# A change to a kernel

A Trainium2 kernel in raw Bass. Each change is traced through the code before it is run; then its result is given, and at the end why.

## The inputs

From the reference program:

~~~python
kernel_name = 'mk_decoder_preln_d1_seqx_r8_e332f2'
~~~

The reference program's inputs, by name, type and shape:

~~~text
x: float32 [64, 128, 128]
ctx_768: float32 [64, 77, 96]
L0_attn_attention_mask: int32 [8, 512]
L0_attn_Wq: float32 [128, 128]
L0_attn_bq: float32 [128]
L0_attn_Wk: float32 [128, 128]
L0_attn_bk: float32 [128]
L0_attn_Wv: float32 [128, 128]
L0_attn_bv: float32 [128]
L0_attn_Wd: float32 [128, 128]
L0_attn_bd: float32 [128]
L0_attn_gamma: float32 [128]
L0_attn_beta: float32 [128]
L0_xattn_Wq: float32 [128, 128]
L0_xattn_bq: float32 [128]
L0_xattn_Wk: float32 [96, 128]
L0_xattn_bk: float32 [128]
L0_xattn_Wv: float32 [96, 128]
L0_xattn_bv: float32 [128]
L0_xattn_Wo: float32 [128, 128]
L0_xattn_bo: float32 [128]
L0_ffn_router_w: float32 [8, 128]
L0_ffn_w1: float32 [8, 128, 512]
L0_ffn_w2: float32 [8, 512, 128]
~~~

## The kernel

This version passes the check below. Parts that the changes do not touch are left out, as marked.

~~~python
from contextlib import ExitStack
import concourse.bass as bass
from concourse import mybir
F32 = mybir.dt.float32
I32 = mybir.dt.int32
U32 = mybir.dt.uint32
ALU = mybir.AluOpType
ACT = mybir.ActivationFunctionType
AX = mybir.AxisListType
ds = bass.ds
P = 128
NB = 64
T = 4
NG = NB // T
NH, HD = 16, 8
HG = 4
NK, CK = 77, 96
E, F = 8, 512
# ... lines 19 to 22 left out
EMPTY = NREG * REG
NTILE = NB + E
ROW = P + 3
BIG = float(1 << 20)
CLAMP = 10000.0
SCALE = HD ** -0.5
EPS = 1e-5
EPS_ATTN, EPS_ATTN_LN = 1e-6, 1e-12
# ... lines 31 to 41 stand in the diff
    at = [n for n, _ in USES].index(name)
    bank = at % 2
    mine = [s for n, s in USES[bank::2]]
    if isinstance(i, int):
        before = sum(min(max(i - LAG[s], 0), NG) for s in mine)
    else:
        before = i * len(mine) - sum(LAG[s] for s in mine)
    return bank, before + sum(1 for n, s in USES[bank:at:2] if runs(s, i))
def decoder_layer(nc, x, ctxT, wA, wC, wr, w1, w2, vrow, vcol, out, expert_rows, y_rows):
    with ExitStack() as ctx:
        def sb(name, shape, dt=F32):
            return ctx.enter_context(nc.sbuf_tensor(name, shape, dt))
        def sem(name):
            return ctx.enter_context(nc.semaphore(name))
        wA_s = sb("wA_s", [P, 6, P])
        wC_s = sb("wC_s", [CK, 2, P])
        wr_s = sb("wr_s", [P, E])
        w1_s = sb("w1_s", [P, E * F])
        w2_s = sb("w2_s", [P, E * FC * P])
        vb = sb("vb", [P, NV, P])
        vc = sb("vc", [P, NV])
        ident = sb("ident", [P, P])
        ones = sb("ones", [P, P])
# ... lines 65 to 70 stand in the diff
        bo_all = sb("bo_all", [P, P])
        tok_i = sb("tok_i", [P, NB], I32)
        e_i = sb("e_i", [P, 3, 2, E], I32)
# ... lines 74 to 80 stand in the diff
        mv = sb("mv", [P, T, 2])
        rs = sb("rs", [P, T])
        xn = sb("xn", [P, T, P])
        xb = sb("xb", [P, T, P])
        xbeta = sb("xbeta", [P, T, P])
        xnT = sb("xnT", [P, T * P])
# ... lines 87 to 101 stand in the diff
        hmv = sb("hmv", [P, T, 2])
        hrs = sb("hrs", [P, T])
# ... lines 104 to 109 left out
        xn2 = sb("xn2", [P, T, P])
        xn2T = sb("xn2T", [P, T * P])
# ... lines 112 to 124 stand in the diff
        mv3 = sb("mv3", [P, T, 2])
        rs3 = sb("rs3", [P, T])
        row = sb("row", [P, T, ROW])
        xn3T = sb("xn3T", [P, T * P])
        lg = sb("lg", [P, T, E])
        top = sb("top", [P, 2, T])
        hot = sb("hot", [P, T, 2, E])
# ... lines 132 to 137 left out
        carry = sb("carry", [P, T + 1, 2 * E])
        tot = sb("tot", [P, T, 2 * E])
        pos = sb("pos", [P, T, 2 * E])
# ... lines 141 to 160 left out
        hid = sb("hid", [P, 2, F])
# ... lines 162 to 169 stand in the diff
        weights_in, ffn_in, x_in, ctx_in = sem("weights_in"), sem("ffn_in"), sem("x_in"), sem("ctx_in")
        consts, zeroed, hmask_ready = sem("consts"), sem("zeroed"), sem("hmask_ready")
        vcopied, bo_filled, bo_ready = sem("vcopied"), sem("bo_filled"), sem("bo_ready")
        cleared = sem("cleared")
        filled = [sem(f"filled{m}") for m in range(2)]
        freed = [sem(f"freed{m}") for m in range(2)]
        stats, moments, rs_part, rs_ready = sem("stats"), sem("moments"), sem("rs_part"), sem("rs_ready")
# ... lines 177 to 183 stand in the diff
        stats2, moments2, rs2_part, rs2_ready = sem("stats2"), sem("moments2"), sem("rs2_part"), sem("rs2_ready")
        xn2_ready = sem("xn2_ready")
        kblk_ready, scored = sem("kblk_ready"), sem("scored")
        m_raw, m_clipped, z_ready, z_clipped, p_ready = (sem("m_raw"), sem("m_clipped"), sem("z_ready"),
                                                         sem("z_clipped"), sem("p_ready"))
        pt_filled, pt_freed, rd_ready = sem("pt_filled"), sem("pt_freed"), sem("rd_ready")
        stats3, moments3, rs3_part, rs3_ready = sem("stats3"), sem("moments3"), sem("rs3_part"), sem("rs3_ready")
        xn3_ready, chosen, placed, eg_ready, sent = (sem("xn3_ready"), sem("chosen"), sem("placed"),
                                                     sem("eg_ready"), sem("sent"))
        table_steps, tails_known, tails_in = sem("table_steps"), sem("tails_known"), sem("tails_in")
        tab_ready, tabT_filled, tables_ready = sem("tab_ready"), sem("tabT_filled"), sem("tables_ready")
        xt_in, xt_used, meta_ready, xtT_ready, h_filled, hid_ready, hT_filled, hT_ready, y_filled, ys_ready, \
            y_sent = ([sem(f"{name}{m}") for m in range(4)] for name in (
                "xt_in", "xt_used", "meta_ready", "xtT_ready", "h_filled", "hid_ready", "hT_filled", "hT_ready",
# ... lines 198 to 204 stand in the diff
            ap = ap.unsqueeze(axis)
            shape = list(ap.shape)
            shape[axis] = n
            return ap.broadcast_to(shape)
        def group(t, g):
            return t[:, ds(g * T, T), :] if not isinstance(g, int) else t[:, g * T:(g + 1) * T, :]
        def wait_apart(eng, sem, count):
            if not isinstance(count, int):
                count = eng.to_reg(count)
# ... lines 214 to 224 stand in the diff
            sp.wait_ge(sent, NG * T * 2 * 16)
            for r in range(NREG):
                at = sp.value_load(tail_i[0:1, r:r + 1], min_val=0, max_val=EMPTY - P)
                sp.dma_start(expert_rows[ds(at, P), :], tail[:]).then_inc(tails_in, 16)
# ... lines 229 to 359 left out
            def step(ins):
                ins.then_inc(table_steps, 1)
                done[0] += 1
                dve.wait_ge(table_steps, done[0])
# ... lines 364 to 423 left out
        def _(pe):
# ... lines 425 to 428 left out
            def begin(name, i):
                m, u = use_of(name, i)
                if not (isinstance(u, int) and u == 0):
                    pe.wait_ge(freed[m], u)
                return bank[m], filled[m]
# ... lines 434 to 444 left out
            def weights_by_values(g, b, i):
                n = g * T + b
                pe.wait_ge(p_ready, n + 1)
                def transposes(c):
                    if not (isinstance(n, int) and n == 0 and c < 2):
                        pe.wait_ge(pt_freed, n * 4 + c - 1)
                    for h in range(HG):
                        at = (c * HG + h) * NK
                        ins = pe.transpose(PT[c % 2][0:NK, h * P:(h + 1) * P], z[:, b % 2, at:at + NK], ident[:])
                    ins.then_inc(pt_filled, 1)
# ... lines 455 to 472 stand in the diff
                for b in range(T):
                    ins = pe.transpose(dst[:, b * P:(b + 1) * P], src(b), ident[:])
                ins.then_inc(done, 1)
            def part(ap):
                return lambda b: ap[:, b * P:(b + 1) * P]
# ... lines 478 to 558 stand in the diff
            ffn_tensor(pe)
        @block.sync
        def _(sp):
            sp.dma_start(vb[:], vrow.unsqueeze(0).broadcast_to([P, NV, P])).then_inc(weights_in, 16)
# ... lines 563 to 566 left out
            def load_x(g):
                if not (isinstance(g, int) and g == 0):
                    sp.wait_ge(x_in, g * 16)
                src = x[ds(g * T, T)] if not isinstance(g, int) else x[g * T:(g + 1) * T]
                sp.dma_start(group(xs, g), src.rearrange("b s h -> s b h")).then_inc(x_in, 16)
# ... lines 572 to 578 stand in the diff
            load_x(0)
            load_ctx(0)
            load_x(1)
            sp.dma_start(w1_s[:], w1).then_inc(ffn_in, 16)
            sp.dma_start(w2_s[:], w2).then_inc(ffn_in, 16)
            load_ctx(1)
            with sp.Fori(2, NG) as g:
                load_x(g)
                load_ctx(g)
            write_tails(sp)
            ffn_load(sp)
            load_y(sp)
        @block.scalar
# ... lines 592 to 598 stand in the diff
            act.wait_ge(weights_in, 80)
            act.mul(bq2s[:], vc[:, V_BQ2:V_BQ2 + 1], SCALE).then_inc(vcopied, 1)
            act.wait_ge(consts, 1)
            act.activation(bv2c[:], ones[:], ACT.Copy, scale=vc[:, V_BV2:V_BV2 + 1]).then_inc(vcopied, 1)
            act.wait_ge(vcopied, 2)
            def empty(dst, name, i, cols=512, rows=P, **kw):
                b, n = use_of(name, i)
                act.wait_ge(filled[b], n + 1)
                if kw:
# ... lines 608 to 662 stand in the diff
        @block.gpsimd
        def _(pool):
            pool.memset(ones[:], 1.0).then_inc(consts, 1)
# ... lines 666 to 672 left out
            pool.iota(tok_i[:], pattern=[[P, NB]], base=0, channel_multiplier=1)
            pool.iota(e_i[:, 0], pattern=[[E * REG, 2], [REG, E]], base=-1, channel_multiplier=0)
# ... lines 675 to 682 stand in the diff
                               pattern=[[-1, P]], channel_multiplier=1)
            pool.affine_select(out=before[:], in_=before[:], compare_op=ALU.is_ge, fill=0.0, base=0,
# ... lines 685 to 693 left out
            def inverse_root(dst, variance, eps, moments, part, ready, g):
                wait_apart(pool, moments, g * T + T)
                pool.tensor_scalar(dst[:], variance, eps, None, ALU.add).then_inc(part, 1)
# ... lines 697 to 743 stand in the diff
                    pool.tensor_tensor(hg[:], hn[:], bc(vb[:, V_GAMMA], 1, T), ALU.mult).then_inc(hg_ready, 1)
# ... lines 745 to 750 stand in the diff
                        for k in range(2):
                            pool.indirect_dma_start(
                                out=expert_rows, out_offset=bass.IndirectOffsetOnAxis(
# ... lines 754 to 759 stand in the diff
        def _(dve):
# ... lines 761 to 766 stand in the diff
                for b in range(T):
                    dve.bn_stats(st[:, b, :], src(b)).then_inc(sem_stats, 1)
                for b in range(T):
                    wait_apart(dve, sem_stats, g * T + b + 1)
                    dve.bn_aggr(mv[:, b, :], st[:, b, :]).then_inc(sem_moments, 1)
            def normal(dst, src, mv, rs, rs_ready, ready, g):
                dve.wait_ge(rs_ready, g + 1)
                for b in range(T):
                    dve.tensor_scalar(dst(b), src(b), mv[:, b, 0:1], rs[:, b:b + 1], ALU.subtract, ALU.mult)\
                       .then_inc(ready, 1)
            def tile_of(g):
                return lambda b: (xs[:, g * T + b, :] if isinstance(g, int)
                                  else xs[:, ds(g * T + b, 1), :].rearrange("p a h -> p (a h)"))
            def softmax_shift(g, b):
                n = g * T + b
                for half in range(2):
# ... lines 783 to 793 left out
                    for q in range(2):
                        c = (2 * half + q) * HG * NK
                        dve.scalar_tensor_tensor(
                            out=z[:, b % 2, c:c + HG * NK].rearrange("p (h k) -> p h k", k=NK),
# ... lines 798 to 812 stand in the diff
                    ins.then_inc(chosen, 1)
                    done[0] += 1
                def settle():
                    dve.wait_ge(chosen, g * CHOOSE + done[0])
# ... lines 817 to 840 left out
            def place(g, i):
                done = [0]
                def step(ins):
                    ins.then_inc(placed, 1)
# ... lines 845 to 850 stand in the diff
                step(dve.reciprocal(row[:, :, P + 1], eg1[:]))
                settle()
# ... lines 853 to 869 stand in the diff
                step(dve.tensor_tensor(pick[:, 1].rearrange("p (b k) e -> p b (k e)", k=2),
                                       hot[:].rearrange("p b k e -> p b (k e)"),
# ... lines 872 to 876 left out
                step(dve.tensor_tensor(slot_f[:], sel[:, 0], sel[:, 1], ALU.add))
                settle()
# ... lines 879 to 895 stand in the diff
                    dve.wait_ge(x1_kept, gr + 1)
                    dve.tensor_tensor(group(xs, gr), bank[m][:].rearrange("p (b h) -> p b h", b=T),
# ... lines 898 to 970 stand in the diff
            combine(dve)
# ... lines 972 to 999 left out
~~~

## The check

Each version is built for the chip and then run in the instruction-level simulator with its race detector on. The run must end, and the outputs must be finite and agree with the reference within bounds. A version can fail by a data race, a semaphore race, a deadlock, NaN or inf, wrong values, a read of memory that it has not written, or a refusal by the build. The simulator fills memory that was never written with NaN and refuses most reads of bytes that still belong to an earlier tile. The race detector takes semaphore waits and drains, with what follows from them, as order. Queue order serves between TensorE's matmuls and transposes, except in the row-tile case below; on another engine it does not order a compute instruction's write after an earlier compute instruction's read, whatever the distance. It also counts as data races, when nothing orders them, two engines on one PSUM bank and 32-partition quadrant, reads included; two matmuls from different row tiles of one tiling mode into one bank and quadrant; and two Pool instructions in which different Q7 cores both read or both write the same 16 partitions, the cores being counted from each operand's start partition. A wait on an engine's compute instruction covers its earlier compute instructions. Most reads of SBUF or PSUM bytes last written under another tensor's name are refused, padding included.

## Change 1, to the kernel above

~~~diff
--- before.py
+++ after.py
@@ -31,11 +31,12 @@
 V_BQ, V_BK, V_BV, V_BD, V_GAMMA, V_BETA, V_BQ2, V_BK2, V_BV2, V_BO2 = range(10)
 NV = 10
 W_Q, W_K, W_V, W_D, W_Q2, W_O2 = range(6)
-USES = [("q2T", "X"), ("k2T", "X"), ("v2", "X"), ("aoT", "R"), ("xnT", "L"), ("x2", "R"),
-        ("pv0", "X"), ("q", "L"), ("k", "L"), ("v", "L"), ("pv1", "X"), ("xn3T", "R"),
-        ("kv", "L"), ("ksum", "L"), ("pv2", "X"), ("num", "L"), ("den", "L"), ("logits", "R"),
-        ("pv3", "X"), ("hs", "L"), ("rank", "R"), ("xn2T", "L")]
-LAG = {"L": 0, "X": 1, "R": 2}
+USES = [("xnT", "L"), ("aoT", "R"), ("q", "L"), ("kp0", "L"), ("kp1", "L"), ("x2", "R"),
+        ("kv0", "L"), ("kv1", "L"), ("pv0", "X"), ("nd0", "L"), ("pvT0", "X"), ("nd1", "L"),
+        ("cT", "L"), ("pv1", "X"), ("hs", "L"), ("pvT1", "X"),
+        ("xn3T", "R"), ("pv2", "X"), ("xn2T", "L"), ("pvT2", "X"), ("logits", "R"), ("q2T", "L"), ("k2T", "L"),
+        ("pv3", "X"), ("v2", "L"), ("pvT3", "X"), ("rank", "R"), ("count", "R")]
+LAG = {"N": -1, "L": 0, "X": 1, "R": 2}
 def runs(stage, i):
     return not isinstance(i, int) or 0 <= i - LAG[stage] < NG
 def use_of(name, i):
@@ -65,6 +66,7 @@
         before = sb("before", [P, P])
         bmask = sb("bmask", [P, P])
         hmask = sb("hmask", [P, HG])
+        hmask16 = sb("hmask16", [P, NH])
         expo = sb("expo", [P, T])
         bq2s = sb("bq2s", [P, 1])
         bv2c = sb("bv2c", [P, P])
@@ -74,7 +76,7 @@
         e_f = sb("e_f", [P, 3, 2, E])
         j_i = sb("j_i", [P, 1], I32)
         j_f = sb("j_f", [P, 1])
-        zeros = sb("zeros", [P, 2048])
+        zeros = sb("zeros", [P, 1024])
         tail = sb("tail", [P, ROW])
         xs = sb("xs", [P, NB, P])
         st = sb("st", [P, T, 6])
@@ -87,15 +89,13 @@
         eq = sb("eq", [P, T * P])
         rq = sb("rq", [P, T * P])
         qT = sb("qT", [P, T * P])
-        kb = sb("kb", [P, T, P])
+        kvb = sb("kvb", [P, T, 2 * P + 1])
         ek = sb("ek", [P, T, P])
         rk = sb("rk", [P, T, P])
         kk = sb("kk", [P, T, P])
-        vv = sb("vv", [P, T, P])
-        kvm = sb("kvm", [P, T, P])
-        ks = sb("ks", [P, T])
-        ksm = sb("ksm", [P, T, P])
-        rden = sb("rden", [P, T * P])
+        kvm = sb("kvm", [P, T, P + NH])
+        rdn = sb("rdn", [P, T, NH])
+        cx = sb("cx", [P, T, P])
         cT = sb("cT", [P, T * P])
         hs = sb("hs", [P, T, P])
         hst = sb("hst", [P, T, 6])
@@ -112,13 +112,14 @@
         cg = sb("cg", [CK, T * NK])
         q2 = sb("q2", [P, T * P])
         k2 = sb("k2", [P, T * NK])
-        v2 = sb("v2", [NK, T, NH, HD + 1])
+        v2 = sb("v2", [NK, T, NH, 64])
+        pvs = sb("pvs", [P, 2, 2 * P])
         kblk = sb("kblk", [P, T, HG, NK])
         mraw = sb("mraw", [P, 2, NH // 2])
         mclip = sb("mclip", [P, 2, NH // 2])
         z = sb("z", [P, 2, NH * NK])
         pT = sb("pT", [NK, 2, NH * P])
-        rd = sb("rd", [P, NH])
+        rd = sb("rd", [P, HG, HG])
         ao = sb("ao", [P, T, P])
         aoT = sb("aoT", [P, T * P])
         st3 = sb("st3", [P, T, 6])
@@ -162,8 +163,8 @@
         hT = sb("hT", [P, 2, F])
         ys = sb("ys", [P, 4, P])
         yt = sb("yt", [P, 4, 1], U32)
-        yb = sb("yb", [P, 2, 2, T, P])
-        ob = sb("ob", [P, 2, T, P])
+        yb = w1_s[:, 0:4 * T * P].rearrange("p (s k b h) -> p s k b h", s=2, k=2, b=T)
+        ob = w1_s[:, 4 * T * P:6 * T * P].rearrange("p (s b h) -> p s b h", s=2, b=T)
         bank = [ctx.enter_context(nc.psum_tensor(f"bank{m}", [P, 512], F32)) for m in range(2)]
         S = ctx.enter_context(nc.psum_tensor("S", [P, HG, 512], F32))
         PT = [ctx.enter_context(nc.psum_tensor(f"PT{m}", [P, 512], F32)) for m in range(2)]
@@ -177,7 +178,7 @@
         xn_ready, xb_ready, xbeta_ready = sem("xn_ready"), sem("xb_ready"), sem("xbeta_ready")
         eq_ready, qT_ready = sem("eq_ready"), sem("qT_ready")
         ek_ready, rk_ready, kk_ready = sem("ek_ready"), sem("rk_ready"), sem("kk_ready")
-        ksm_ready = sem("ksm_ready")
+        kvm_ready, rdn_ready = sem("kvm_ready"), sem("rdn_ready")
         hstats, hmoments, hrs_part, hrs_ready = sem("hstats"), sem("hmoments"), sem("hrs_part"), sem("hrs_ready")
         hn_ready, hg_part, hg_ready, x1_ready, x1_kept = (sem("hn_ready"), sem("hg_part"), sem("hg_ready"),
                                                           sem("x1_ready"), sem("x1_kept"))
@@ -198,7 +199,7 @@
                 "y_filled", "ys_ready", "y_sent"))
         y_in, y_added, out_ready, out_stored = ([sem(f"{name}{m}") for m in range(2)] for name in (
             "y_in", "y_added", "out_ready", "out_stored"))
-        CLEARS = 2 * NB * P // (P * 16) + 1
+        CLEARS = 2 * NB * P // (P * 8) + 1
         block = ctx.enter_context(nc.Block())
         CHOOSE, PLACE = 12, 16
         def bc(ap, axis, n):
@@ -214,11 +215,11 @@
             eng.wait_ge(consts, 5)
             eng.wait_ge(sem, count)
         def iterations(eng, body):
-            for i in (0, 1):
+            for i in range(3):
                 body(i)
-            with eng.Fori(2, NG) as i:
+            with eng.Fori(3, NG - 1) as i:
                 body(i)
-            for i in (NG, NG + 1):
+            for i in range(NG - 1, NG + 2):
                 body(i)
         def write_tails(sp):
             sp.wait_ge(tails_known, 1)
@@ -455,18 +456,28 @@
                 transposes(0)
                 transposes(1)
                 pv, done = begin(f"pv{b}", i)
-                for c in range(4):
-                    pe.wait_ge(pt_freed, n * 4 + c + 1)
-                    for h in range(c * HG, c * HG + HG):
-                        ins = pe.matmul(pv[:, h * (HD + 1):(h + 1) * (HD + 1)], pT[:, b % 2, h * P:(h + 1) * P],
-                                        v2[:, b, h, :], start=True, stop=True)
-                    if c < 2:
-                        transposes(c + 2)
+                for q in range(HG):
+                    pe.wait_ge(pt_freed, n * 4 + q + 1)
+                    at = slice(64 * (q % 2), 64 * (q % 2) + 64)
+                    for j in range(HG):
+                        h = q * HG + j
+                        ins = pe.matmul(pv[at, (q // 2) * P:(q // 2 + 1) * P], v2[:, b, h, :],
+                                        pT[:, b % 2, h * P:(h + 1) * P], start=(j == 0), stop=(j == HG - 1))
+                    if q < 2:
+                        transposes(q + 2)
                 ins.then_inc(done, 1)
-            def each_tile(name, i, lhsT, rhs, width=P):
+            def output_T(g, b, i):
+                m, u = use_of(f"pv{b}", i)
+                pe.wait_ge(freed[m], u + 1)
+                dst, done = begin(f"pvT{b}", i)
+                for half in range(2):
+                    ins = pe.transpose(dst[:, half * P:(half + 1) * P], pvs[:, b % 2, half * P:(half + 1) * P],
+                                       ident[:])
+                ins.then_inc(done, 1)
+            def each_tile(name, i, lhsT, rhs, width=P, tiles=range(T)):
                 dst, done = begin(name, i)
-                for b in range(T):
-                    ins = pe.matmul(dst[:, b * width:(b + 1) * width], lhsT(b), rhs(b), start=True, stop=True)
+                for n, b in enumerate(tiles):
+                    ins = pe.matmul(dst[:, n * width:(n + 1) * width], lhsT(b), rhs(b), start=True, stop=True)
                 ins.then_inc(done, 1)
             def transpose_tiles(name, i, src):
                 dst, done = begin(name, i)
@@ -478,81 +489,103 @@
             def body(i):
                 L, X, R = runs("L", i), runs("X", i), runs("R", i)
                 gx, gr = i - 1, i - 2
-                if X:
-                    m, u = use_of("xn2T", i - 1)
+                if L:
+                    pe.wait_ge(xn_ready, i * T + T)
+                    transpose_tiles("xnT", i, lambda b: xn[:, b, :])
+                if X:
+                    scores(gx, 0)
+                if R:
+                    transpose_tiles("aoT", i, lambda b: ao[:, b, :])
+                if L:
+                    m, u = use_of("xnT", i)
+                    pe.wait_ge(freed[m], u + 1)
+                    dst, done = begin("q", i)
+                    pe.matmul(dst[:], wA_s[:, W_Q], xnT[:], start=True, stop=True).then_inc(done, 1)
+                    for half in range(2):
+                        each_tile(f"kp{half}", i, part(xnT),
+                                  lambda b: wA_s[:, W_K:W_V + 1].rearrange("p a h -> p (a h)"),
+                                  width=2 * P, tiles=range(2 * half, 2 * half + 2))
+                if R:
+                    m, u = use_of("aoT", i)
+                    pe.wait_ge(freed[m], u + 1)
+                    each_tile("x2", i, part(aoT), lambda b: wA_s[:, W_O2])
+                if X:
+                    scores(gx, 1)
+                if L:
+                    m, u = use_of("kp1", i)
+                    pe.wait_ge(freed[m], u + 1)
+                    pe.wait_ge(kk_ready, i + 1)
+                    for half in range(2):
+                        each_tile(f"kv{half}", i, lambda b: kk[:, b, :], lambda b: kvb[:, b, P:2 * P + 1],
+                                  width=P + 1, tiles=range(2 * half, 2 * half + 2))
+                if X:
+                    weights_by_values(gx, 0, i)
+                if L:
+                    pe.wait_ge(qT_ready, i + 1)
+                    numerators(i, 0)
+                if X:
+                    output_T(gx, 0, i)
+                if L:
+                    numerators(i, 1)
+                if X:
+                    scores(gx, 2)
+                if L:
+                    m, u = use_of("nd1", i)
+                    pe.wait_ge(freed[m], u + 1)
+                    transpose_tiles("cT", i, lambda b: cx[:, b, :])
+                if X:
+                    weights_by_values(gx, 1, i)
+                if L:
+                    m, u = use_of("cT", i)
+                    pe.wait_ge(freed[m], u + 1)
+                    each_tile("hs", i, part(cT), lambda b: wA_s[:, W_D])
+                if X:
+                    output_T(gx, 1, i)
+                    scores(gx, 3)
+                if R:
+                    pe.wait_ge(xn3_ready, gr * T + T)
+                    transpose_tiles("xn3T", i, lambda b: row[:, b, 0:P])
+                if X:
+                    weights_by_values(gx, 2, i)
+                if L:
+                    pe.wait_ge(xn2_ready, i * T + T)
+                    transpose_tiles("xn2T", i, lambda b: xn2[:, b, :])
+                if X:
+                    output_T(gx, 2, i)
+                if R:
+                    m, u = use_of("xn3T", i)
+                    pe.wait_ge(freed[m], u + 1)
+                    each_tile("logits", i, part(xn3T), lambda b: wr_s[:], width=E)
+                if L:
+                    m, u = use_of("xn2T", i)
                     pe.wait_ge(freed[m], u + 1)
                     dst, done = begin("q2T", i)
                     pe.matmul(dst[:], wA_s[:, W_Q2], xn2T[:], start=True, stop=True).then_inc(done, 1)
-                    pe.wait_ge(ctx_in, gx * 16 + 16)
+                    pe.wait_ge(ctx_in, i * 16 + 16)
                     dst, done = begin("k2T", i)
                     pe.matmul(dst[:, 0:T * NK], wC_s[:, 0], cg[:], start=True, stop=True).then_inc(done, 1)
+                if X:
+                    weights_by_values(gx, 3, i)
+                if L:
                     dst, done = begin("v2", i)
                     for b in range(T):
                         ins = pe.matmul(dst[0:NK, b * P:(b + 1) * P], cg[:, b * NK:(b + 1) * NK], wC_s[:, 1],
                                         start=True, stop=True)
                     ins.then_inc(done, 1)
-                    scores(gx, 0)
-                if R:
-                    transpose_tiles("aoT", i, lambda b: ao[:, b, :])
-                if L:
-                    pe.wait_ge(xn_ready, i * T + T)
-                    transpose_tiles("xnT", i, lambda b: xn[:, b, :])
-                if R:
-                    m, u = use_of("aoT", i)
-                    pe.wait_ge(freed[m], u + 1)
-                    each_tile("x2", i, part(aoT), lambda b: wA_s[:, W_O2])
-                if X:
-                    scores(gx, 1)
-                    weights_by_values(gx, 0, i)
-                if L:
-                    m, u = use_of("xnT", i)
-                    pe.wait_ge(freed[m], u + 1)
-                    dst, done = begin("q", i)
-                    pe.matmul(dst[:], wA_s[:, W_Q], xnT[:], start=True, stop=True).then_inc(done, 1)
-                    each_tile("k", i, part(xnT), lambda b: wA_s[:, W_K])
-                    each_tile("v", i, part(xnT), lambda b: wA_s[:, W_V])
-                if X:
-                    scores(gx, 2)
-                    weights_by_values(gx, 1, i)
-                if R:
-                    pe.wait_ge(xn3_ready, gr * T + T)
-                    transpose_tiles("xn3T", i, lambda b: row[:, b, 0:P])
-                if L:
-                    m, u = use_of("v", i)
-                    pe.wait_ge(freed[m], u + 1)
-                    pe.wait_ge(kk_ready, i + 1)
-                    each_tile("kv", i, lambda b: kk[:, b, :], lambda b: vv[:, b, :])
-                    each_tile("ksum", i, lambda b: kk[:, b, :], lambda b: ones[:, 0:1], width=1)
-                if X:
-                    scores(gx, 3)
-                    weights_by_values(gx, 2, i)
-                if L:
-                    m, u = use_of("kv", i)
-                    pe.wait_ge(freed[m], u + 1)
-                    pe.wait_ge(qT_ready, i + 1)
-                    each_tile("num", i, lambda b: kvm[:, b, :], part(qT))
-                    pe.wait_ge(ksm_ready, i + 1)
-                    each_tile("den", i, lambda b: ksm[:, b, :], part(qT))
-                if R:
-                    m, u = use_of("xn3T", i)
-                    pe.wait_ge(freed[m], u + 1)
-                    each_tile("logits", i, part(xn3T), lambda b: wr_s[:], width=E)
-                if X:
-                    weights_by_values(gx, 3, i)
-                if L:
-                    m, u = use_of("num", i)
-                    pe.wait_ge(freed[m], u + 1)
-                    each_tile("hs", i, part(cT), lambda b: wA_s[:, W_D])
+                if X:
+                    output_T(gx, 3, i)
                 if R:
                     pe.wait_ge(chosen, (gr + 1) * CHOOSE)
+                    flat = hot[:].rearrange("p b k e -> p (b k e)")
                     dst, done = begin("rank", i)
-                    flat = hot[:].rearrange("p b k e -> p (b k e)")
-                    w = T * 2 * E
-                    pe.matmul(dst[:, 0:w], before[:], flat, start=True, stop=True)
-                    pe.matmul(dst[:, w:2 * w], ones[:], flat, start=True, stop=True).then_inc(done, 1)
-                if L:
-                    pe.wait_ge(xn2_ready, i * T + T)
-                    transpose_tiles("xn2T", i, lambda b: xn2[:, b, :])
+                    pe.matmul(dst[:, 0:T * 2 * E], before[:], flat, start=True, stop=True).then_inc(done, 1)
+                    dst, done = begin("count", i)
+                    pe.matmul(dst[:, 0:T * 2 * E], ones[:], flat, start=True, stop=True).then_inc(done, 1)
+            def numerators(i, half):
+                m, u = use_of(f"kv{half}", i)
+                pe.wait_ge(freed[m], u + 1)
+                each_tile(f"nd{half}", i, part(qT), lambda b: kvm[:, b, :], width=P + NH,
+                          tiles=range(2 * half, 2 * half + 2))
             iterations(pe, body)
             pe.wait_ge(tab_ready, 1)
             pe.transpose(bank[0][0:4, 0:P], tab[:, 4:8], ident[:]).then_inc(tabT_filled, 1)
@@ -572,7 +605,7 @@
             def load_ctx(g):
                 c = T * NK
                 if not (isinstance(g, int) and g == 0):
-                    b, n = use_of("v2", g)
+                    b, n = use_of("v2", g - 1)
                     sp.wait_ge(filled[b], n + 1)
                 src = ctxT[:, ds(g * c, c)] if not isinstance(g, int) else ctxT[:, g * c:(g + 1) * c]
                 sp.dma_start(cg[:], src).then_inc(ctx_in, 16)
@@ -592,7 +625,7 @@
         def _(act):
             act.wait_ge(zeroed, 2)
             for rows in y_rows:
-                flat = rows.rearrange("(a p r) h -> a p (r h)", p=P, r=16)
+                flat = rows.rearrange("(a p r) h -> a p (r h)", p=P, r=8)
                 for a in range(flat.shape[0]):
                     act.dma_start(flat[a], zeros[:]).then_inc(cleared, 16)
             act.dma_start(expert_rows[EMPTY:EMPTY + P, :], tail[:]).then_inc(cleared, 16)
@@ -608,55 +641,68 @@
                     act.activation(dst, bank[b][0:rows, 0:cols], ACT.Identity, **kw).then_inc(freed[b], 1)
                 else:
                     act.copy(dst, bank[b][0:rows, 0:cols]).then_inc(freed[b], 1)
-            def weights_out(g, b):
+            def exponentials(g, b):
                 n = g * T + b
                 act.wait_ge(z_clipped, n + 1)
                 act.activation(z[:, b % 2, :], z[:, b % 2, :], ACT.Exp).then_inc(p_ready, 1)
-            def weights_T(g, b):
+            def weights_T(g, b, i):
                 n = g * T + b
                 for c in range(4):
                     act.wait_ge(pt_filled, n * 4 + c + 1)
                     act.copy(pT[:, b % 2, c * 512:(c + 1) * 512], PT[c % 2][0:NK, :]).then_inc(pt_freed, 1)
+                empty(pvs[:, b % 2, :], f"pv{b}", i, cols=2 * P)
             def body(i):
                 L, X, R = runs("L", i), runs("X", i), runs("R", i)
-                gx = i - 1
-                if X:
-                    empty(q2[:], "q2T", i, bias=bq2s[:], scale=SCALE)
-                    empty(k2[:], "k2T", i, cols=T * NK, bias=vc[:, V_BK2:V_BK2 + 1])
-                    b, n = use_of("v2", i)
-                    act.wait_ge(filled[b], n + 1)
-                    act.copy(v2[:, :, :, 0:HD], bank[b][0:NK, :].rearrange("k (b h d) -> k b h d", b=T, d=HD))\
-                       .then_inc(freed[b], 1)
+                gx, gr = i - 1, i - 2
+                if L:
+                    empty(xnT[:], "xnT", i)
                 if R:
                     empty(aoT[:], "aoT", i)
-                if L:
-                    empty(xnT[:], "xnT", i)
-                if X:
-                    weights_out(gx, 0)
-                    weights_T(gx, 0)
                 if L:
                     b, n = use_of("q", i)
                     act.wait_ge(filled[b], n + 1)
                     act.activation(eq[:], bank[b][:], ACT.Exp, bias=vc[:, V_BQ:V_BQ + 1]).then_inc(eq_ready, 1)
-                    b, n = use_of("k", i)
-                    act.wait_ge(freed[b], n + 1)
-                    act.activation(ek[:], kb[:], ACT.Exp).then_inc(ek_ready, 1)
-                if X:
-                    weights_out(gx, 1)
-                    weights_T(gx, 1)
+                    act.activation(rq[:], bank[b][:], ACT.Relu, bias=vc[:, V_BQ:V_BQ + 1]).then_inc(freed[b], 1)
+                if X:
+                    exponentials(gx, 0)
+                if L:
+                    for half in range(2):
+                        b, n = use_of(f"kp{half}", i)
+                        act.wait_ge(freed[b], n + 1)
+                    act.activation(ek[:], kvb[:, :, 0:P], ACT.Exp).then_inc(ek_ready, 1)
+                    act.activation(rk[:], kvb[:, :, 0:P], ACT.Relu).then_inc(rk_ready, 1)
+                if X:
+                    weights_T(gx, 0, i)
+                    exponentials(gx, 1)
+                if L:
+                    empty(cT[:], "cT", i)
+                if X:
+                    weights_T(gx, 1, i)
+                    exponentials(gx, 2)
                 if R:
                     empty(xn3T[:], "xn3T", i)
                 if X:
-                    weights_out(gx, 2)
-                    weights_T(gx, 2)
-                if X:
-                    weights_out(gx, 3)
-                    weights_T(gx, 3)
-                if R:
-                    act.wait_ge(chosen, (i - 1) * CHOOSE)
+                    weights_T(gx, 2, i)
+                if L:
+                    empty(xn2T[:], "xn2T", i)
+                if X:
+                    exponentials(gx, 3)
+                if L:
+                    empty(q2[:], "q2T", i, bias=bq2s[:], scale=SCALE)
+                    empty(k2[:], "k2T", i, cols=T * NK, bias=vc[:, V_BK2:V_BK2 + 1])
+                if X:
+                    weights_T(gx, 3, i)
+                if L:
+                    m, u = use_of("v2", i)
+                    act.wait_ge(filled[m], u + 1)
+                    heads = bank[m][0:NK, :].rearrange("k (g j d) -> k g j d", j=HG, d=HD)
+                    into = v2[:].rearrange("k b (q j) c -> k (b q) j c", j=HG)
+                    for j in range(HG):
+                        ins = act.copy(into[:, :, j, j * HD:(j + 1) * HD], heads[:, :, j, :])
+                    ins.then_inc(freed[m], 1)
+                if R:
+                    act.wait_ge(chosen, (gr + 1) * CHOOSE)
                     act.activation(eg[:], gap[:], ACT.Exp).then_inc(eg_ready, 1)
-                if L:
-                    empty(xn2T[:], "xn2T", i)
             iterations(act, body)
             ffn_scalar(act)
             store_out(act)
@@ -675,8 +721,11 @@
             pool.iota(e_i[:, 1], pattern=[[0, 2], [-1, E]], base=E, channel_multiplier=0)
             pool.iota(e_i[:, 2], pattern=[[0, 2], [1, E]], base=0, channel_multiplier=0)
             pool.iota(j_i[:], pattern=[[0, 1]], base=0, channel_multiplier=1)
-            pool.memset(v2[:], 1.0).then_inc(zeroed, 1)
+            pool.memset(kvb[:], 1.0)
+            pool.memset(v2[:], 0.0).then_inc(zeroed, 1)
             pool.wait_ge(zeroed, 1)
+            for j in range(HG):
+                pool.memset(v2[:].rearrange("k b (q j) c -> k (b q) j c", j=HG)[:, :, j, 32 + j:33 + j], 1.0)
             pool.iota(tail[:, P:P + 1].bitcast(I32), pattern=[[0, 1]], base=int(BIG), channel_multiplier=0)\
                 .then_inc(zeroed, 1)
             pool.affine_select(out=ident[:], in_=ident[:], compare_op=ALU.not_equal, fill=1.0, base=0,
@@ -697,47 +746,18 @@
                 pool.wait_ge(part, g + 1)
                 pool.tensor_tensor(dst[:], dst[:], expo[:], ALU.pow).then_inc(ready, 1)
             pool.wait_ge(weights_in, 80)
-            pool.wait_ge(hmask_ready, 1)
+            pool.wait_ge(hmask_ready, 2)
             pool.wait_ge(bo_ready, 1)
-            def z_clip(g, b):
-                n = g * T + b
-                wait_apart(pool, z_ready, n * 4 + 4)
-                pool.tensor_scalar(z[:, b % 2, :], z[:, b % 2, :], 0.0, None, ALU.min).then_inc(z_clipped, 1)
             def body(i):
-                L, X, R = runs("L", i), runs("X", i), runs("R", i)
-                gx, gr = i - 1, i - 2
-                if L:
-                    inverse_root(rs, mv[:, :, 1], EPS, moments, rs_part, rs_ready, i)
-                if X:
-                    b, n = use_of("k2T", i)
-                    pool.wait_ge(freed[b], n + 1)
-                    for b in range(T):
-                        pool.tensor_tensor(kblk[:, b], bc(k2[:, b * NK:(b + 1) * NK], 1, HG),
-                                           bc(hmask[:], 2, NK), ALU.mult).then_inc(kblk_ready, 1)
+                N, L, R = runs("N", i), runs("L", i), runs("R", i)
+                gr = i - 2
                 if L:
                     pool.wait_ge(xn_ready, i * T + T)
                     pool.tensor_tensor(xb[:], xn[:], bc(vb[:, V_BD], 1, T), ALU.add).then_inc(xb_ready, 1)
                     pool.tensor_tensor(xbeta[:], group(xs, i), bc(vb[:, V_BETA], 1, T), ALU.add)\
                         .then_inc(xbeta_ready, 1)
-                if X:
-                    z_clip(gx, 0)
                 if R:
                     inverse_root(rs3, mv3[:, :, 1], EPS, moments3, rs3_part, rs3_ready, gr)
-                if L:
-                    b, n = use_of("k", i)
-                    wait_apart(pool, freed[b], n + 1)
-                    pool.tensor_scalar(rk[:], kb[:], 0.0, None, ALU.max).then_inc(rk_ready, 1)
-                if X:
-                    z_clip(gx, 1)
-                if L:
-                    b, n = use_of("ksum", i)
-                    pool.wait_ge(freed[b], n + 1)
-                    pool.tensor_tensor(ksm[:], bc(bmask[:], 1, T), bc(ks[:], 2, P), ALU.mult)\
-                        .then_inc(ksm_ready, 1)
-                if X:
-                    z_clip(gx, 2)
-                if X:
-                    z_clip(gx, 3)
                 if L:
                     inverse_root(hrs, hmv[:, :, 1], EPS_ATTN_LN, hmoments, hrs_part, hrs_ready, i)
                     pool.wait_ge(hn_ready, i * T + T)
@@ -745,6 +765,13 @@
                     inverse_root(rs2, mv2[:, :, 1], EPS, moments2, rs2_part, rs2_ready, i)
                     wait_apart(pool, x1_ready, i + 1)
                     pool.tensor_tensor(group(xs, i), x1[:], bc(bo_all[:], 1, T), ALU.add).then_inc(x1_kept, 1)
+                    m, u = use_of("k2T", i)
+                    pool.wait_ge(freed[m], u + 1)
+                    for b in range(T):
+                        pool.tensor_tensor(kblk[:, b], bc(k2[:, b * NK:(b + 1) * NK], 1, HG),
+                                           bc(hmask[:], 2, NK), ALU.mult).then_inc(kblk_ready, 1)
+                if N:
+                    inverse_root(rs, mv[:, :, 1], EPS, moments, rs_part, rs_ready, i + 1)
                 if R:
                     wait_apart(pool, placed, (gr + 1) * PLACE)
                     for b in range(T):
@@ -754,6 +781,7 @@
                                     ap=slot[:, b * 2 + k:b * 2 + k + 1], axis=0),
                                 in_=row[:, b, :], in_offset=None,
                                 bounds_check=EMPTY - 1, oob_is_err=False).then_inc(sent, 16)
+            inverse_root(rs, mv[:, :, 1], EPS, moments, rs_part, rs_ready, 0)
             iterations(pool, body)
             ffn_scatter(pool)
         @block.vector
@@ -761,6 +789,8 @@
             dve.wait_ge(consts, 5)
             dve.tensor_reduce(hmask[:], bmask[:].rearrange("p (q j d) -> p j q d", q=HG, d=HD)[:, :, :, 0],
                               AX.X, ALU.add).then_inc(hmask_ready, 1)
+            dve.tensor_copy(hmask16[:], bmask[:].rearrange("p (h d) -> p h d", d=HD)[:, :, 0]).then_inc(hmask_ready, 1)
+            dve.wait_ge(hmask_ready, 2)
             dve.wait_ge(bo_filled, 1)
             dve.tensor_tensor(bo_all[:], PT[0][:, 0:P], vb[:, V_BO2], ALU.add).then_inc(bo_ready, 1)
             def moments_of(src, st, mv, sem_stats, sem_moments, g):
@@ -798,15 +828,18 @@
                             in0=S[:, 2 * half + q, 0:HG * NK].rearrange("p (h k) -> p h k", k=NK),
                             scalar=-CLAMP, in1=bc(mclip[:, half, q * HG:(q + 1) * HG], 2, NK),
                             op0=ALU.max, op1=ALU.subtract).then_inc(z_ready, 1)
+                dve.wait_ge(z_ready, n * 4 + 4)
+                dve.tensor_scalar(z[:, b % 2, :], z[:, b % 2, :], 0.0, None, ALU.min).then_inc(z_clipped, 1)
             def softmax_divide(g, b, i):
                 n = g * T + b
-                m, u = use_of(f"pv{b}", i)
-                pv = bank[m][:, 0:NH * (HD + 1)].rearrange("p (h c) -> p h c", c=HD + 1)
+                m, u = use_of(f"pvT{b}", i)
+                pv = bank[m][:, 0:2 * P].rearrange("p (q c) -> p q c", c=64)
                 dve.wait_ge(filled[m], u + 1)
-                dve.reciprocal(rd[:], pv[:, :, HD]).then_inc(rd_ready, 1)
+                dve.reciprocal(rd[:], pv[:, :, 32:32 + HG]).then_inc(rd_ready, 1)
                 dve.wait_ge(rd_ready, n + 1)
-                dve.tensor_tensor(ao[:, b, :].rearrange("p (h d) -> p h d", d=HD), pv[:, :, 0:HD],
-                                  bc(rd[:], 2, HD), ALU.mult).then_inc(freed[m], 1)
+                dve.tensor_tensor(ao[:, b, :].rearrange("p (q j d) -> p q j d", j=HG, d=HD),
+                                  pv[:, :, 0:32].rearrange("p q (j d) -> p q j d", d=HD),
+                                  bc(rd[:], 3, HD), ALU.mult).then_inc(freed[m], 1)
             def choose(g, i):
                 done = [0]
                 def step(ins):
@@ -845,6 +878,11 @@
                     done[0] += 1
                 def settle():
                     dve.wait_ge(placed, g * PLACE + done[0])
+                for name, into in (("rank", pos), ("count", tot)):
+                    m, u = use_of(name, i)
+                    dve.wait_ge(filled[m], u + 1)
+                    dve.tensor_copy(into[:], bank[m][:, 0:T * 2 * E].rearrange("p (b e) -> p b e", b=T))\
+                       .then_inc(freed[m], 1)
                 dve.wait_ge(eg_ready, g + 1)
                 step(dve.tensor_scalar(eg1[:], eg[:], 1.0, None, ALU.add))
                 settle()
@@ -853,17 +891,16 @@
                 step(dve.tensor_tensor(row[:, :, P + 2], eg[:], row[:, :, P + 1], ALU.mult))
                 toks = tok_i[:, g * T:(g + 1) * T] if isinstance(g, int) else tok_i[:, ds(g * T, T)]
                 step(dve.tensor_copy(row[:, :, P].bitcast(I32), toks))
+                dve.wait_ge(freed[m], u + 1)
+                for b in range(T):
+                    if b:
+                        settle()
+                    step(dve.tensor_tensor(carry[:, b + 1, :], carry[:, b, :], tot[:, b, :], ALU.add))
                 m, u = use_of("rank", i)
-                dve.wait_ge(filled[m], u + 1)
-                step(dve.tensor_copy(tot[:], bank[m][:, T * 2 * E:2 * T * 2 * E]
-                                     .rearrange("p (b e) -> p b e", b=T)))
-                for b in range(T):
-                    settle()
-                    step(dve.tensor_tensor(carry[:, b + 1, :], carry[:, b, :], tot[:, b, :], ALU.add))
+                dve.wait_ge(freed[m], u + 1)
                 settle()
-                dve.tensor_tensor(pos[:], bank[m][:, 0:T * 2 * E].rearrange("p (b e) -> p b e", b=T),
-                                  carry[:, 0:T, :], ALU.add).then_inc(freed[m], 1)
-                dve.wait_ge(freed[m], u + 1)
+                step(dve.tensor_tensor(pos[:], pos[:], carry[:, 0:T, :], ALU.add))
+                settle()
                 step(dve.tensor_copy(carry[:, 0, :], carry[:, T, :]))
                 hot8 = hot[:].rearrange("p b k e -> p (b k) e")
                 step(dve.tensor_tensor(pick[:, 0], hot8, pos[:].rearrange("p b (k e) -> p (b k) e", k=2), ALU.mult))
@@ -879,17 +916,23 @@
                 step(dve.tensor_tensor(slot[:], slot_f[:], over[:], ALU.add))
                 assert done[0] == PLACE
             def body(i):
-                L, X, R = runs("L", i), runs("X", i), runs("R", i)
+                N, L, X, R = (runs(stage, i) for stage in "NLXR")
                 gx, gr = i - 1, i - 2
-                if L:
-                    wait_apart(dve, x_in, i * 16 + 16)
-                    moments_of(tile_of(i), st, mv, stats, moments, i)
                 if X:
                     softmax_shift(gx, 0)
                 if L:
-                    normal(lambda b: xn[:, b, :], tile_of(i), mv, rs, rs_ready, xn_ready, i)
-                if X:
-                    softmax_shift(gx, 1)
+                    dve.wait_ge(eq_ready, i + 1)
+                    m, u = use_of("q", i)
+                    dve.wait_ge(freed[m], u + 1)
+                    dve.scalar_tensor_tensor(out=qT[:], in0=eq[:], scalar=1.0, in1=rq[:], op0=ALU.min, op1=ALU.add)\
+                       .then_inc(qT_ready, 1)
+                    for half in range(2):
+                        m, u = use_of(f"kp{half}", i)
+                        dve.wait_ge(filled[m], u + 1)
+                        dve.tensor_tensor(kvb[:, 2 * half:2 * half + 2, 0:2 * P],
+                                          bank[m][:].rearrange("p (b h) -> p b h", b=2),
+                                          bc(vb[:, V_BK:V_BV + 1].rearrange("p a h -> p (a h)"), 1, 2),
+                                          ALU.add).then_inc(freed[m], 1)
                 if R:
                     m, u = use_of("x2", i)
                     dve.wait_ge(filled[m], u + 1)
@@ -898,73 +941,83 @@
                                       group(xs, gr), ALU.add).then_inc(freed[m], 1)
                     wait_apart(dve, freed[m], u + 1)
                     moments_of(tile_of(gr), st3, mv3, stats3, moments3, gr)
-                if X:
-                    softmax_divide(gx, 0, i)
-                if L:
-                    m, u = use_of("q", i)
-                    dve.wait_ge(filled[m], u + 1)
-                    dve.wait_ge(eq_ready, i + 1)
-                    dve.tensor_scalar(rq[:], bank[m][:], vc[:, V_BQ:V_BQ + 1], 0.0, ALU.add, ALU.max)\
-                       .then_inc(freed[m], 1)
-                    dve.wait_ge(freed[m], u + 1)
-                    dve.scalar_tensor_tensor(out=qT[:], in0=eq[:], scalar=1.0, in1=rq[:], op0=ALU.min, op1=ALU.add)\
-                       .then_inc(qT_ready, 1)
-                    for name, dst, bias in (("k", kb, V_BK), ("v", vv, V_BV)):
-                        m, u = use_of(name, i)
-                        dve.wait_ge(filled[m], u + 1)
-                        dve.tensor_tensor(dst[:], bank[m][:].rearrange("p (b h) -> p b h", b=T),
-                                          bc(vb[:, bias], 1, T), ALU.add).then_inc(freed[m], 1)
-                if X:
-                    softmax_shift(gx, 2)
                 if L:
                     dve.wait_ge(ek_ready, i + 1)
                     dve.wait_ge(rk_ready, i + 1)
                     dve.scalar_tensor_tensor(out=kk[:], in0=ek[:], scalar=1.0, in1=rk[:], op0=ALU.min, op1=ALU.add)\
                        .then_inc(kk_ready, 1)
+                if X:
+                    softmax_shift(gx, 1)
                 if R:
                     if not (isinstance(gr, int) and gr == 0):
                         dve.wait_ge(sent, gr * (T * 2 * 16))
                     normal(lambda b: row[:, b, 0:P], tile_of(gr), mv3, rs3, rs3_ready, xn3_ready, gr)
-                if X:
-                    softmax_divide(gx, 1, i)
-                if L:
-                    m, u = use_of("kv", i)
-                    dve.wait_ge(filled[m], u + 1)
-                    dve.tensor_tensor(kvm[:], bank[m][:].rearrange("p (b h) -> p b h", b=T), bc(bmask[:], 1, T),
-                                      ALU.mult).then_inc(freed[m], 1)
-                    m, u = use_of("ksum", i)
-                    dve.wait_ge(filled[m], u + 1)
-                    dve.tensor_scalar(ks[:], bank[m][:, 0:T], EPS_ATTN, None, ALU.add).then_inc(freed[m], 1)
-                if X:
-                    softmax_shift(gx, 3)
-                    softmax_divide(gx, 2, i)
-                if L:
-                    m, u = use_of("den", i)
-                    dve.wait_ge(filled[m], u + 1)
-                    dve.reciprocal(rden[:], bank[m][:]).then_inc(freed[m], 1)
-                    dve.wait_ge(freed[m], u + 1)
-                    m, u = use_of("num", i)
-                    dve.tensor_tensor(cT[:], bank[m][:], rden[:], ALU.mult).then_inc(freed[m], 1)
-                if R:
-                    choose(gr, i)
-                if X:
-                    softmax_divide(gx, 3, i)
+                if L:
+                    for half in range(2):
+                        m, u = use_of(f"kv{half}", i)
+                        pair = slice(2 * half, 2 * half + 2)
+                        got = bank[m][:, 0:2 * (P + 1)].rearrange("p (b h) -> p b h", b=2)
+                        dve.wait_ge(filled[m], u + 1)
+                        dve.tensor_tensor(kvm[:, pair, 0:P], got[:, :, 0:P], bc(bmask[:], 1, 2), ALU.mult)\
+                           .then_inc(kvm_ready, 1)
+                        dve.scalar_tensor_tensor(out=kvm[:, pair, P:P + NH],
+                                                 in0=got[:, :, P:P + 1].broadcast_to([P, 2, NH]), scalar=EPS_ATTN,
+                                                 in1=bc(hmask16[:], 1, 2), op0=ALU.add, op1=ALU.mult)\
+                           .then_inc(freed[m], 1)
+                    attention_divide(i, 0)
+                if X:
+                    softmax_divide(gx, 0, i)
+                if L:
+                    attention_divide(i, 1)
+                if X:
+                    softmax_shift(gx, 2)
                 if L:
                     m, u = use_of("hs", i)
                     dve.wait_ge(filled[m], u + 1)
+                    dve.wait_ge(xb_ready, i + 1)
                     dve.tensor_tensor(hs[:], bank[m][:].rearrange("p (b h) -> p b h", b=T), xb[:], ALU.add)\
                        .then_inc(freed[m], 1)
                     wait_apart(dve, freed[m], u + 1)
                     moments_of(lambda b: hs[:, b, :], hst, hmv, hstats, hmoments, i)
-                if R:
-                    place(gr, i)
+                if X:
+                    softmax_divide(gx, 1, i)
                 if L:
                     normal(lambda b: hn[:, b, :], lambda b: hs[:, b, :], hmv, hrs, hrs_ready, hn_ready, i)
+                if X:
+                    softmax_shift(gx, 3)
+                if L:
                     dve.wait_ge(hg_ready, i + 1)
+                    dve.wait_ge(xbeta_ready, i + 1)
                     dve.tensor_tensor(x1[:], hg[:], xbeta[:], ALU.add).then_inc(x1_ready, 1)
                     wait_apart(dve, x1_ready, i + 1)
                     moments_of(lambda b: x1[:, b, :], st2, mv2, stats2, moments2, i)
                     normal(lambda b: xn2[:, b, :], lambda b: x1[:, b, :], mv2, rs2, rs2_ready, xn2_ready, i)
+                if X:
+                    softmax_divide(gx, 2, i)
+                if R:
+                    choose(gr, i)
+                if N:
+                    wait_apart(dve, x_in, (i + 1) * 16 + 16)
+                    moments_of(tile_of(i + 1), st, mv, stats, moments, i + 1)
+                if X:
+                    softmax_divide(gx, 3, i)
+                if N:
+                    normal(lambda b: xn[:, b, :], tile_of(i + 1), mv, rs, rs_ready, xn_ready, i + 1)
+                if R:
+                    place(gr, i)
+            def attention_divide(i, half):
+                m, u = use_of(f"nd{half}", i)
+                pair = slice(2 * half, 2 * half + 2)
+                got = bank[m][:, 0:2 * (P + NH)].rearrange("p (b h) -> p b h", b=2)
+                dve.wait_ge(filled[m], u + 1)
+                dve.reciprocal(rdn[:, pair, :], got[:, :, P:P + NH]).then_inc(rdn_ready, 1)
+                dve.wait_ge(rdn_ready, i * 2 + half + 1)
+                dve.tensor_tensor(cx[:, pair, :].rearrange("p b (h d) -> p b h d", d=HD),
+                                  got[:, :, 0:P].rearrange("p b (h d) -> p b h d", d=HD),
+                                  bc(rdn[:, pair, :], 3, HD), ALU.mult).then_inc(freed[m], 1)
+            dve.wait_ge(x_in, 16)
+            moments_of(tile_of(0), st, mv, stats, moments, 0)
+            normal(lambda b: xn[:, b, :], tile_of(0), mv, rs, rs_ready, xn_ready, 0)
             iterations(dve, body)
             make_tables(dve)
             ffn_vector(dve)
~~~

### Trace

1. The diff in order.
- USES goes from 22 to 28 names over two banks; LAG gains "N": -1. `v2`, `q2T`, `k2T` move from stage X to L.
- New hmask16; zeros halves to 1024 columns; kb, vv, ks, ksm, rden give way to kvb, rdn, cx; v2 becomes [NK, T, NH, 64]; pvs is new; rd becomes [P, HG, HG].
- yb and ob become views of w1_s.
- Semaphores kvm_ready and rdn_ready replace ksm_ready; CLEARS uses P*8.
- `iterations` runs 0, 1, 2, then Fori(3, NG-1), then NG-1 to NG+1.
- PE: transposed pv, output_T, merged k/v projections, rank and count split.
- SP: load_ctx uses `use_of("v2", g - 1)`.
- ACT: y_rows cleared with r=8; new copies into v2 and pvs.
- Pool: memsets of kvb and v2, kblk moved to L, inverse_root one group ahead.
- DVE: z clip, attention_divide, reordered body, rank/count copies in place.

2. USES. Even indices are bank 0: xnT L, q L, kp1 L, kv0 L, pv0 X, pvT0 X, cT L, hs L, xn3T R, xn2T L, logits R, k2T L, v2 L, rank R. That is 14 names: 9 L, 2 X, 3 R, lag sum 2+6 = 8. Bank 1: aoT R, kp0 L, x2 R, kv1 L, nd0 L, nd1 L, pv1 X, pvT1 X, pv2 X, pvT2 X, q2T L, pv3 X, pvT3 X, count R. The PE body issues begins in each bank in that list order, for example pv0, nd0, pvT0, nd1, cT, pv1, hs, pvT1. The orders agree.

3. Does the symbolic form of `use_of` hold in `iterations`? `before = i * len(mine) - sum(LAG...)` equals the clipped form when every i - LAG is between 0 and NG, so i from 2 to NG. The loop runs 3 to 14; N there gives groups 4 to 15, and i=15 gives i+1 = 16, which runs() rejects. It is exact for the engines that use `iterations`.

4. hmask16, v2 and kvb. Pool writes ones to kvb, zeros to v2, waits `zeroed` 1, then writes ones at columns 32+j; the tail iota raises `zeroed` to 2. ACT waits `zeroed` 2 before its copies into columns j*8 to j*8+8 of v2, so the later memsets are covered. DVE waits consts 5, incremented after them. Column 256 of kvb is read by PE as the 1.0 sum column; DVE writes only 0:256. First reads find written bytes.

5. Transposed pv. For q=0, rows 0-63 and columns 0-127 take four matmuls, `start=(j == 0)`; q=2 uses the same quadrants, columns 128-255. The q=2 start clears the bits of the bank, but the q=0 group is finished by then, so its data stays, as the Trainium skill's PSUM page says only bits are cleared. q=1 and q=3 use rows 64-127. Each of v2's 64 columns is zero outside its head's strip, so heads add without mixing.

6. Can ACT overwrite v2 or q2 while group i-1 still reads them? PE issues scores(gx,3) before q2T and k2T, and weights_by_values(gx,3) before v2. ACT waits on those fills, which cover the earlier PE reads. kblk waits on freed of k2T, later still. This reuse is ordered.

7. place(): steps are eg1, reciprocal, product, token = 4; carry 4 makes 8; pos 9; carry 0 makes 10. The old count was 4 + tot 1 + carry 4 + carry 1 = 10 too, so PLACE = 16 stands. The wait on freed for count covers the tot copy, that for rank the pos copy.

8. yb and ob in w1_s: 6*512 = 3072 of 4096 columns. load_y's and combine's waits are among left-out lines; no verdict is drawn from them. The name is w1_s on both sides.

9. load_ctx. PE reads cg in k2T and in v2 of iteration i, now group i. SP does `load_ctx(0)`, `load_ctx(1)`, then `with sp.Fori(2, NG) as g:`. For g=1, use_of("v2", 0) is exact: 8 earlier L uses, wait filled[0] >= 9, which is v2 of group 0.

10. For the first loop trip g=2, the argument is g - 1, symbolic, with value 1. Is the linear form right there? It gives before = 1*14 - 8 = 6. `runs` returns True for a non-int, so every bank 0 name ahead of v2 counts: 12. n = 18, and the wait is filled[0] >= 19.

11. The true count at iteration 1: iteration 0 fills bank 0 nine times (L only). Iteration 1 then fills xnT, q, kp1, kv0, pv0, pvT0, cT, hs, xn2T, k2T, v2, as no R runs. These are 10 to 20: k2T is fill 19, v2 is fill 20. Linear R counting takes off 3 and the True runs add xn3T and logits back, 2, so the wait is one short.

12. So SP passes after k2T of group 1. PE then does `weights_by_values(gx, 3, i)` and only afterwards the v2 matmuls `cg[:, b * NK:(b + 1) * NK]` of group 1. `sp.dma_start(cg[:], src)` writes all of cg meanwhile. Does anything else hold it? load_x(2) waits x_in >= 32, two early loads; the weight loads carry no wait. The k2T fill covers only PE instructions before it. Nothing orders the DMA after the v2 reads.

13. For g=3, g-1 = 2: before = 20, n = 32, and the true count is 9+11+12 = 32. Exact from there on, so the fault is the single trip g=2. The old code passed g itself, at least 2, so it never left the linear range.

14. Forecast: the pipeline counts, accumulation groups and reuses checked above close, but the second group's v2 matmuls and the third context load touch cg with no order between them, on every schedule. The race detector should report this data race.

Verdict before the run: it fails with a data race (chance of passing: 4 in 100).

### Result

The version failed with a data race.

~~~text
RaceCondition: Single-core race (core 0)
READ(cg) without proper synchronization with prior op WRITE(cg) that updates ctx_in to 48, but this READ only waited on ctx_in >= 32. The prior op is SDMA packets on HWDGE queue of SP (qSPDynamicHW) engines 0,1,2,3,4,5,6,7,8,9,10,11,12,13,14,15 (#12 on engine 0).
Prior Instruction I-3463 :  SP DMACopy out=[dt.float32@cg_set:[[308, 96], [1, 308]], R64[SP_bcreg0_lo:SP_bcreg0_hi]] in=[dt.float32@ctxT_set:R[SP_tmp_3461][[4928, 96], [1, 308]], R64[SP_bcreg0_lo:SP_bcreg0_hi]] queue=qSPDynamicHW mode=Copy oob_is_err=True cce_op=AluOpType.bypass single_packet=False ant_dge_precooked=True  update:S[ctx_in]+=16
Current Instruction I-382 :  PE Matmult wait:S[freed0]>=19 out=[dt.float32@bank0_set:[[512, 77], [1, 128]]] in=[dt.float32@wC_s_set+128:[[256, 96], [1, 128]], dt.float32@cg_set:[[308, 96], [1, 77]]] start_tensor_calc=True stop_tensor_calc=True tile_size=(128, 128) tile_position=(0, 0) 
~~~

## Trying a fix

Step 10 found it, with steps 11 to 13: the write that takes `ctx_in` to 48 is `load_ctx(2)`, released at `filled[0]` 19 instead of 20, while the group 1 `v2` matmul, waiting on `freed0` >= 19, reads `cg`. Unrolling that one load restores the exact integer count.

~~~diff
--- before.py
+++ after.py
@@ -616,5 +616,7 @@
             sp.dma_start(w2_s[:], w2).then_inc(ffn_in, 16)
             load_ctx(1)
-            with sp.Fori(2, NG) as g:
+            load_x(2)
+            load_ctx(2)
+            with sp.Fori(3, NG) as g:
                 load_x(g)
                 load_ctx(g)
~~~

`load_ctx(2)` now takes the clipped form: 9 + 10 earlier names, so it waits for fill 20, the last `v2` matmul of group 1. The loop passes 2 to 14, where the linear form is exact. Load order and totals stay the same, and PE reaches fill 20 needing only the first two loads. What remains is a second fault hidden so far, most plausibly in the reordered body or in the `w1_s` views, whose waits are left out. Chance of passing: 77 in 100.

The patched version passed the check.

The pass confirms that the one `load_ctx(2)` count was all that this check rejected; the patched version was not run on a chip. The patch cures the fault: the wait becomes fill 20, and later trips keep theirs. It adds no order beyond the `v2` reads and gives up no part of the change, only a rolled loop trip. The forecast's possible second fault did not show. No other printed place needs mending.

## Why change 1 failed

The deciding rule is the code's own arithmetic: the linear form of `use_of` holds only where every stage runs and none is clipped, from 2 to NG - 1, while an int always takes the exact form. Before the change `v2` ran at stage X, so the shift by one lay in the stage and the loop passed a plain `g`.

A chip could be harmed too: the Trainium skill's big-picture page says engines synchronise only through semaphores, so group 1's values could come from group 2's context (not run).

The trace in hindsight. The forecast before the first run was right. Steps 10 to 12 decided it, and they hold. Step 13's count also holds: for value 2 the wait is 33, and the true earlier count is 32.

Step 5 is loosely worded in "zero outside its head's strip": column 32 + j also holds 1.0, written by the memset loop, so that head sums are formed; its conclusion is unaffected. Step 8 left `load_y` and `combine` open, and step 4 rested partly on left-out `consts` increments. The patched version keeps those lines, so the simulator pass settles both for the check.

To carry over. When a loop variable is shifted before it enters a count that has an exact branch for ints and a linear branch for loop values, compute the linear branch at the first and the last trip and compare it with the exact one.
